# A change to a kernel

A Trainium2 kernel in raw Bass. Each change is traced through the code before it is run; then its result is given, and at the end why.

## The inputs

The reference program's inputs, by name, type and shape:

~~~text
x: float32 [32, 64, 128, 128]
L0_conv_W_Q: float32 [8, 64, 8]
L0_conv_W_K: float32 [8, 64, 8]
L0_conv_W_V: float32 [8, 64, 8]
L0_conv_W_O: float32 [64, 64]
L0_conv_ffn1_w: float32 [64, 64]
L0_conv_ffn1_b: float32 [64]
L0_conv_ffn2_w: float32 [64, 64]
L0_conv_ffn2_b: float32 [64]
L0_conv_g1: float32 [64]
L0_conv_b1: float32 [64]
L0_conv_g2: float32 [64]
L0_conv_b2: float32 [64]
L1_conv_norm1_g: float32 [64]
L1_conv_norm1_b: float32 [64]
L1_conv_fgn_l1_w: float32 [32, 128]
L1_conv_fgn_dw_w: float32 [32, 1, 3, 3]
L1_conv_fgn_gc_w: float32 [32, 32]
L1_conv_fgn_gc_b: float32 [32]
L1_conv_fgn_head_w: float32 [1152, 32]
L1_conv_fgn_head_b: float32 [1152]
L1_conv_norm2_g: float32 [64]
L1_conv_norm2_b: float32 [64]
L1_conv_ffn1_w: float32 [128, 64]
L1_conv_ffn_dw_w: float32 [128, 1, 3, 3]
L1_conv_se1_w: float32 [32, 128]
L1_conv_se1_b: float32 [32]
L1_conv_se2_w: float32 [128, 32]
L1_conv_se2_b: float32 [128]
L1_conv_ffn2_w: float32 [64, 128]
L1_conv_ffn2_b: float32 [64]
~~~

## The kernel

This version passes the check below. Parts that the changes do not touch are left out, as marked.

~~~python
from contextlib import ExitStack
import concourse.bass as bass
from concourse import mybir
F32 = mybir.dt.float32
F32R = mybir.dt.float32r
ALU = mybir.AluOpType
ACT = mybir.ActivationFunctionType
X = mybir.AxisListType.X
P = 128
C = 64
H = W = 128
KX = W // 2 + 1
KG = 33
NH, HD = 8, 8
RPC = 4
CH = RPC * W
NCH = (H // 2) // RPC
NY = 32
FG = 32
NQ = 4
QY = H // NQ
KR = 5
NK = KX // KR
FN = KR * QY
T9 = 9
PI = 3.1415925025939941
HALF_PI = 1.5707963267948966
TINY = 1e-30
SET_LN_EXP = 6
SET_SIGMOID = 2
HEAD_W1H2, HEAD_B1, HEAD_B2, HEAD_W1H1, HEAD_W2H1 = 0, FG, FG + 1, 2 * FG, 3 * FG
HEAD_GROUPS = (HEAD_W1H2, HEAD_W1H1, HEAD_W2H1)
VECS = ["g1", "b1", "f1b", "f2b", "g2", "b2", "n1g", "n1b", "n2g", "n2b", "ob", "gcb", "se2b",
        "se1b", "gate_mul", "gate_add", "minus_b2", "eps", "half_pi", "three", "tiny_mag", "tiny", "se2b3", "f2c"]
NLOADED = VECS.index("eps")
def build(nc, x, vec, tabs, wqkv, wo, f1t, f2, l1t, dwt, gct, head, head_b, w1t, d9, se1t, se2t, w2t, ones, out):
    n_img = x.shape[0]
    ctx = ExitStack()
    with ctx:
        def sb(name, n, parts=P, dtype=F32):
            return ctx.enter_context(nc.sbuf_tensor(name, [parts, n], dtype))
        def sem(name):
            return ctx.enter_context(nc.semaphore(name))
        TB = sb("tables", 3 * P + 130 + 3 * 256 + P)
        o = [0]
        def tab(n):
            o[0] += n
            return TB[:, o[0] - n:o[0]]
        IDN, CEN, ONE = tab(P), tab(P), tab(P)
        DFTW = tab(130)
        DRE, DIM = tab(256), tab(256)
        ICS = tab(256)
        IFW = tab(P)
        V = sb("vectors", len(VECS))
        WQ = sb("w_qkv", 3 * 2 * C)
        WO = sb("w_o", P)
        W1 = sb("w_ffn1", P)
        W2 = sb("w_ffn2", P)
        LW = sb("w_local", NQ * P)
        DW = sb("w_dw", T9)
        GC = sb("w_gate", P)
        HW = sb("w_head", T9 * P)
        NEGI = sb("neg_identity", P, dtype=F32R)
        CW1 = sb("w_conv1", T9 * P, dtype=F32R)
        CW2 = sb("w_conv2", T9 * P, dtype=F32R)
        PR = sb("parts", T9 * P + 2 * FN + 4 * FN, dtype=F32R)
        SE1 = sb("w_se1", FG)
        SE2 = sb("w_se2", P, FG)
        WF = sb("w_out", 2 * P)
        SM = sb("small", 64)
        XC = sb("x_chan", NCH * CH)
        AR = sb("arena", 35844)
        PS = ctx.enter_context(nc.psum_tensor("ps", [P, 8, 512], F32))
        def vec_of(name, parts=P):
            i = VECS.index(name)
            return V[0:parts, i:i + 1]
        def area(off, n):
            return AR[:, off:off + n]
        XP1 = area(0, 8192)
        o[0] = 8192
        def part(n):
            o[0] += n
            return area(o[0] - n, n)
        PROD = part(RPC * 2 * 512)
        PV = [part(RPC * 2 * 512) for _ in range(2)]
        QS = [part(RPC * 384) for _ in range(2)]
        XN = [part(CH) for _ in range(4)]
        SC, EX, PB, OS, Y0, Y1 = (part(CH) for _ in range(6))
        SQ = [part(CH) for _ in range(3)]
        RS = [part(CH) for _ in range(3)]
        XH = [part(CH) for _ in range(3)]
        XT = part(CH)
        MX, SU, RI = part(C), part(C), part(C)
        AF = area(8192, 2 * KG * P)
        RE, IM, MG, TT = (area(16640 + i * KG * H, KG * H) for i in range(4))
        MPW = H + 2
        MP = area(0, (KX + 2) * MPW)
        LPW = QY + 2
        LP = area(8710, (KX + 2) * LPW)
        AC, UU = area(31200, KX * QY), area(13068, KX * QY)
        LOC = area(16640, NQ * KX * QY)
        HWG = PR[:, 0:T9 * P]
        MXF = [PR[:, T9 * P + i * FN:T9 * P + (i + 1) * FN] for i in range(2)]
        LOCP = [PR[:, T9 * P + (2 + i) * FN:T9 * P + (3 + i) * FN] for i in range(4)]
        FMP = area(24960, KX * H)
        PD = [area(8710 + i * T9 * FN, T9 * FN) for i in range(4)]
        EE = [area(14470, T9 * FN), area(33280, T9 * FN)]
        DEN = [area(15910 + i * FN, FN) for i in range(2)]
        RDN = [area(34720 + i * FN, FN) for i in range(4)]
        LSUM, GMUL = SM[:, 40:45], SM[:, 45:46]
        FM2, FP2 = area(0, KG * H), area(4224, KG * H)
        SN, CO = area(8448, KG * H), area(12672, KG * H)
        ZA, ZB = area(16896, C * P), area(25088, C * P)
        BF = area(0, C * P)
        XPW = W + 2
        XP = area(0, (H + 2) * XPW)
        HID = area(16900, H * W)
        o[0] = 33284
        SQE = part(CH)
        RSE = SQE
        XNE = [part(CH) for _ in range(2)]
        XW = [PR[:, i * 6 * XPW:(i + 1) * 6 * XPW] for i in range(2)]
        UE = [part(CH) for _ in range(2)]
        OB = [area(i * CH, CH) for i in range(2)]
        WS = area(2 * CH, 2 * P)
        SUMH = SM[:, 8:8 + NY]
# ... lines 127 to 129 left out
        WN = area((2 * T9 + 1) * P, P)
# ... lines 131 to 168 left out
        s_scores = sem("s_scores")
        s_score_max = sem("s_score_max")
        s_exp_sum = sem("s_exp_sum")
        s_exp_sum_inv = sem("s_exp_sum_inv")
        s_probs = sem("s_probs")
        s_dft_w_made = sem("s_dft_w_made")
        s_dft_h_copied = sem("s_dft_h_copied")
        s_dft_h_made = sem("s_dft_h_made")
        s_mag_squared = sem("s_mag_squared")
        s_re_im_squares = sem("s_re_im_squares")
        s_mag_ln = sem("s_mag_ln")
        s_mag = sem("s_mag")
        s_im_abs = sem("s_im_abs")
        s_phase_den_ln = sem("s_phase_den_ln")
        s_im_factor = sem("s_im_factor")
        s_phase_den = sem("s_phase_den")
        s_mag_done = sem("s_mag_done")
        s_half_tan = sem("s_half_tan")
        s_half_angle = sem("s_half_angle")
        s_phase_den_inv = sem("s_phase_den_inv")
        s_im_sign = sem("s_im_sign")
        s_borders_zeroed = sem("s_borders_zeroed")
        s_phase_done = sem("s_phase_done")
        s_spectrum_padded = sem("s_spectrum_padded")
# ... lines 193 to 251 left out
        s_vec_constants = sem("s_vec_constants")
# ... lines 253 to 259 left out
        def bank(b, n=512, off=0):
            return PS[:, b, off:off + n]
        lay3 = lambda a, n: a.rearrange("p (a b) -> p a b", b=n)
        def later(n, least=1):
            return not isinstance(n, int) or n >= least
        SUM_FIRST, SUM_THEN = (0, 1), (2, 3)
        QKV_BANK = (2, 3, 0, 2)
# ... lines 267 to 302 left out
            def sum_values(rows):
                pvv = PV[u % 2].rearrange("p (m r c) -> p r m c", r=RPC, m=NH)
                for r in rows:
                    for m in range(NH // 2):
                        i = pe.matmul(bank(4, W, r * W), pvv[:, r, m], IDN, start=(r == 0 and m == 0),
                                      stop=(r == RPC - 1 and m == NH // 2 - 1), skip_group_check=True)
                return i
# ... lines 310 to 343 left out
        def rstd(act, im, k, src, dst, var, last_read, ln, done):
            act.wait_ge(var, im * NCH + k + 1)
            if later(k):
                act.wait_ge(last_read, im * NCH + k)
            act.activation(dst, src, ACT.Ln, bias=vec_of("eps")).then_inc(ln, 1)
            act.wait_ge(ln, im * NCH + k + 1)
            act.activation(dst, dst, ACT.Exp, scale=-0.5).then_inc(done, 1)
        def a_act(act, im, k, u, live):
# ... lines 352 to 379 left out
            def take_qkv(rows):
                qsv = QS[u % 2].rearrange("p (j r c) -> p r j c", j=3, r=RPC)
                for r in rows:
                    act.wait_ge(s_qkv_made, im * (NCH * RPC) + RPC * k + r + 1)
                    act.activation(qsv[:, r], bank(QKV_BANK[r], 384).rearrange("p (j c) -> p j c", j=3),
                                   ACT.Copy).then_inc(s_qkv_copied, 1)
# ... lines 386 to 399 left out
            if ff:
                act.wait_ge(s_centred3, im * NCH + k - 2)
                act.activation(SQ[2], bank(7), ACT.Square).then_inc(s_square3, 1)
            if at:
                act.wait_ge(s_attn_projected, im * NCH + k - 1)
                act.activation(Y0, bank(5), ACT.Relu).then_inc(s_attn_relu, 1)
        def a_dve(dve, im, k, u, live):
            qk, sm, _, ff, nm, _ = live
            if sm:
# ... lines 409 to 411 left out
                if later(kk):
                    dve.wait_ge(s_score_exp, im * NCH + kk)
                dve.tensor_reduce(SC, lay3(PROD, HD), X, ALU.add).then_inc(s_scores, 1)
            if qk:
                dve.wait_ge(s_rstd1, im * NCH + k + 1)
                if later(k):
                    dve.wait_ge(s_normed1, im * NCH + k)
                dve.scalar_tensor_tensor(out=XH[0], in0=bank(0), scalar=vec_of("g1"), in1=RS[0],
                                         op0=ALU.mult, op1=ALU.mult).then_inc(s_scaled1, 1)
            if sm:
                kk = k - 1
                dve.wait_ge(s_scores, im * NCH + kk + 1)
                dve.tensor_reduce(MX, sc, X, ALU.max).then_inc(s_score_max, 1)
                dve.wait_ge(s_score_max, im * NCH + kk + 1)
                dve.tensor_tensor(sc, sc, MX.unsqueeze(2).broadcast_to([P, C, NH]), ALU.subtract).then_inc(s_scores_shifted, 1)
            if nm:
                kk = k - 4
# ... lines 429 to 431 left out
                dve.scalar_tensor_tensor(out=XH[2], in0=bank(7), scalar=vec_of("n1g"), in1=RS[2],
                                         op0=ALU.mult, op1=ALU.mult).then_inc(s_scaled3, 1)
            if sm:
                kk = k - 1
                ex = lay3(EX, NH)
                dve.wait_ge(s_score_exp, im * NCH + kk + 1)
                dve.tensor_reduce(SU, ex, X, ALU.add).then_inc(s_exp_sum, 1)
                dve.wait_ge(s_exp_sum, im * NCH + kk + 1)
                dve.reciprocal(RI, SU).then_inc(s_exp_sum_inv, 1)
                dve.wait_ge(s_exp_sum_inv, im * NCH + kk + 1)
                if later(kk):
                    dve.wait_ge(s_pv_products, im * NCH + kk)
                dve.tensor_tensor(lay3(PB, NH), ex, RI.unsqueeze(2).broadcast_to([P, C, NH]), ALU.mult).then_inc(s_probs, 1)
            if ff:
                kk = k - 3
# ... lines 447 to 449 left out
                dve.scalar_tensor_tensor(out=XH[1], in0=bank(6), scalar=vec_of("f2c"), in1=RS[1],
                                         op0=ALU.add, op1=ALU.mult).then_inc(s_scaled2, 1)
                dve.wait_ge(s_scaled2, im * NCH + kk + 1)
                dve.scalar_tensor_tensor(out=XH[1], in0=XH[1], scalar=vec_of("g2"), in1=XC[:, bass.ds(kk * CH, CH)],
                                         op0=ALU.mult, op1=ALU.add).then_inc(s_residual_added, 1)
            if qk:
                q = QS[u % 2].rearrange("p (j g n d) -> p j g n d", j=3, g=2 * RPC, n=NH)
# ... lines 457 to 461 left out
                dve.tensor_tensor(pr, q[:, 0].unsqueeze(3).broadcast_to(shape),
                                  q[:, 1].unsqueeze(2).broadcast_to(shape), ALU.mult).then_inc(s_qk_products, 1)
        def a_pool(pool, im, k, u, live):
            if live[1]:
                kk = k - 1
                pool.wait_ge(s_probs, im * NCH + kk + 1)
                if later(kk, 2):
                    pool.wait_ge(s_attn_summed, im * NCH + kk - 1)
                v = QS[(u - 1) % 2].rearrange("p (j r s m d) -> p j r s m d", j=3, r=RPC, s=2, m=NH)[:, 2]
                pb = PB.rearrange("p (r s n m) -> p r s n m", r=RPC, s=2, n=NH)
# ... lines 472 to 477 left out
                i.then_inc(s_pv_products, 1)
                pool.wait_ge(s_pv_products, im * NCH + kk + 1)
                n = NH // 2 * CH
                pool.tensor_tensor(tile_[:, 0:n], tile_[:, 0:n], tile_[:, n:2 * n], ALU.add).then_inc(s_pv_halved, 1)
        def pipeline(eng, stage, im):
            live = lambda k: tuple(0 <= k - j < NCH for j in range(6))
            for k in range(8):
                stage(eng, im, k, k % 4, live(k))
            with eng.Fori(2, NCH // 4) as k4:
                for u in range(4):
                    stage(eng, im, k4 * 4 + u, u, (True,) * 6)
            for k in range(NCH, NCH + 5):
                stage(eng, im, k, k % 4, live(k))
        B1 = [(i, min(3, C - i)) for i in range(0, C, 3)]
        B2 = [(i, min(4, KG - i)) for i in range(0, KG, 4)]
        NB1, NB2 = len(B1), len(B2)
        GP = 3
        NP = NB2 // GP
        PIECES = [(B2[GP * p][0], sum(n for _, n in B2[GP * p:GP * p + GP])) for p in range(NP)]
        af = AF.rearrange("p (r k m) -> p r k m", r=2, k=KG)
        afc = AF.rearrange("p (r k g c) -> p r k g c", r=2, k=KG, g=2)
        def piece(a, p):
            return a[:, PIECES[p][0] * H:(PIECES[p][0] + PIECES[p][1]) * H]
        def b_pe(pe, im):
            pe.wait_ge(s_pixels_copied, (im + 1) * NCH)
# ... lines 503 to 508 left out
                                  stop=(j == n - 1), skip_group_check=True)
                i.then_inc(s_dft_w_made, 1)
            pe.wait_ge(s_dft_w_copied[0], (im + 1) * (NB1 // 2))
            pe.wait_ge(s_dft_w_copied[1], (im + 1) * (NB1 // 2))
            for g, (k0, n) in enumerate(B2):
                if g >= 4:
                    pe.wait_ge(s_dft_h_copied, im * NB2 + g - 3)
                for j in range(n):
                    a, b = af[:, 0, k0 + j], af[:, 1, k0 + j]
                    for ri in range(2):
                        dst = bank(2 * (g % 4) + ri, H, j * H)
                        pe.matmul(dst, a, DRE[:, ri * H:(ri + 1) * H], start=(j == 0), stop=False,
                                  skip_group_check=True)
                        i = pe.matmul(dst, b, DIM[:, ri * H:(ri + 1) * H], start=False, stop=(j == n - 1),
                                      skip_group_check=True)
                i.then_inc(s_dft_h_made, 1)
        def b1_evac(eng, im, me, copy):
            for g, (c0, n) in enumerate(B1):
                if g % 2 == me:
                    eng.wait_ge(s_dft_w_made, im * NB1 + g + 1)
                    src = bank(g % 4, n * 130).rearrange("p (c r k) -> p r k c", c=n, r=2)
                    for h in range(2):
                        i = copy(afc[:, :, :, h, c0:c0 + n], src[:, :, 32 * h:32 * h + KG])
                    i.then_inc(s_dft_w_copied[me], 1)
        def b_act(act, im):
            b1_evac(act, im, 0, lambda o_, i_: act.activation(o_, i_, ACT.Copy))
            def power(dst, src, p, expo, bias, ready, ln, done):
                act.wait_ge(ready, im * NP + p + 1)
                act.activation(piece(dst, p), piece(src, p), ACT.Ln, bias=vec_of(bias)).then_inc(ln, 1)
                act.wait_ge(ln, im * NP + p + 1)
                act.activation(piece(dst, p), piece(dst, p), ACT.Exp, scale=expo).then_inc(done, 1)
            def magnitude(p):
                power(MG, MG, p, 0.5, "tiny", s_mag_squared, s_mag_ln, s_mag)
            def absolute(p):
                act.wait_ge(s_mag_squared, im * NP + p + 1)
                act.activation(piece(TT, p), piece(IM, p), ACT.Abs).then_inc(s_im_abs, 1)
            def inverse(p):
                power(TT, TT, p, -1.0, "tiny", s_phase_den, s_phase_den_ln, s_phase_den_inv)
            for g, (k0, n) in enumerate(B2):
                act.wait_ge(s_dft_h_made, im * NB2 + g + 1)
                act.activation(RE[:, k0 * H:(k0 + n) * H], bank(2 * (g % 4), n * H), ACT.Copy)
                act.activation(IM[:, k0 * H:(k0 + n) * H], bank(2 * (g % 4) + 1, n * H), ACT.Copy).then_inc(s_dft_h_copied, 1)
                if g % GP == GP - 1:
                    p = g // GP
                    act.wait_ge(s_dft_h_copied, im * NB2 + g + 1)
                    act.activation(piece(MG, p), piece(RE, p), ACT.Square)
                    act.activation(piece(TT, p), piece(IM, p), ACT.Square).then_inc(s_re_im_squares, 1)
                elif g % GP == 0 and g:
                    absolute(g // GP - 1)
                    magnitude(g // GP - 1)
                elif g % GP == 1 and g > 1:
                    inverse(g // GP - 1)
            absolute(NP - 1)
            magnitude(NP - 1)
            inverse(NP - 1)
            for p in range(NP):
                act.wait_ge(s_im_sign, im * NP + p + 1)
                act.activation(piece(IM, p), piece(IM, p), ACT.Copy, scale=-4.0).then_inc(s_im_factor, 1)
            for p in range(NP):
                act.wait_ge(s_phase_den, im * NP + p + 1)
                act.activation(piece(MG, p), piece(MG, p), ACT.Identity, bias=vec_of("tiny_mag")).then_inc(s_mag_done, 1)
                act.wait_ge(s_half_tan, im * NP + p + 1)
                act.activation(piece(RE, p), piece(RE, p), ACT.Arctan).then_inc(s_half_angle, 1)
        def b_dve(dve, im):
            b1_evac(dve, im, 1, lambda o_, i_: dve.tensor_copy(o_, i_))
            def sums(p):
                dve.wait_ge(s_re_im_squares, im * NP + p + 1)
                dve.tensor_tensor(piece(MG, p), piece(MG, p), piece(TT, p), ALU.add).then_inc(s_mag_squared, 1)
            def denominator(p):
                dve.wait_ge(s_im_abs, im * NP + p + 1)
                dve.tensor_scalar(piece(IM, p), piece(IM, p), 0.0, 0.5, ALU.is_ge, ALU.subtract).then_inc(s_im_sign, 1)
                dve.wait_ge(s_mag, im * NP + p + 1)
                dve.tensor_tensor(piece(TT, p), piece(TT, p), piece(MG, p), ALU.add).then_inc(s_phase_den, 1)
            def half_tan(p):
                dve.wait_ge(s_phase_den_inv, im * NP + p + 1)
                dve.scalar_tensor_tensor(out=piece(RE, p), in0=piece(RE, p), scalar=TINY, in1=piece(TT, p),
                                         op0=ALU.add, op1=ALU.mult).then_inc(s_half_tan, 1)
            for p in range(NP):
                sums(p)
                denominator(p)
                half_tan(p)
            dve.wait_ge(s_dft_h_made, (im + 1) * NB2)
            dve.memset(mp[:, 0:KX + 2:KX + 1, :], 0.0).then_inc(s_borders_zeroed, 1)
            dve.memset(mp[:, 1:KX + 1, 0:MPW:MPW - 1], 0.0).then_inc(s_borders_zeroed, 1)
            dve.memset(lp[:, 0:KX + 2:KX + 1, :], 0.0).then_inc(s_borders_zeroed, 1)
            for p in range(NP):
                dve.wait_ge(s_half_angle, im * NP + p + 1)
                dve.wait_ge(s_im_factor, im * NP + p + 1)
                dve.scalar_tensor_tensor(out=piece(RE, p), in0=piece(RE, p), scalar=0.5 * HALF_PI, in1=piece(IM, p),
                                         op0=ALU.subtract, op1=ALU.mult).then_inc(s_phase_done, 1)
        mp = MP.rearrange("p (k y) -> p k y", y=MPW)
        lp = LP.rearrange("p (k y) -> p k y", y=LPW)
        xpv = XP.rearrange("p (r c) -> p r c", c=XPW)
        def b_sync(sp, im):
            sp.wait_ge(s_dft_h_made, (im + 1) * NB2)
            for p, (k0, n) in enumerate(PIECES):
                for lo, src, ready in ((0, MG, s_mag_done), (C, RE, s_phase_done)):
                    sp.wait_ge(ready, im * NP + p + 1)
                    v = lay3(src, H)
                    k1 = max(k0, 1)
                    sp.dma_start(mp[lo:lo + C, 1 + k0:1 + k0 + n, 1:1 + H], v[0:C, k0:k0 + n]).then_inc(s_spectrum_padded, 16)
                    sp.dma_start(mp[lo:lo + C, 33 + k1:33 + k0 + n, 1:1 + H], v[C:P, k1:k0 + n]).then_inc(s_spectrum_padded, 16)
        C1R = 13
        NC1 = KX // C1R
        def c_pe(pe, im):
            pe.wait_ge(s_spectrum_padded, (im + 1) * (64 * NP))
            pe.wait_ge(s_borders_zeroed, (im + 1) * 3)
            for g in range(NC1):
# ... lines 617 to 625 left out
        CUT = [0] + [C1R * (g + 1) - 1 for g in range(NC1 - 1)] + [KX]
        FIRST = 3
        def cut(a, g):
            return a[:, CUT[g] * QY:CUT[g + 1] * QY]
        def c_act(act, im):
            load_set(act, SET_SIGMOID)
            for g in range(NC1 + 1):
                if g < NC1:
                    act.wait_ge(s_local_made, im * NC1 + g + 1)
                    act.activation(lp[:, 1 + g * C1R:1 + (g + 1) * C1R], lay3(bank(g % 2, C1R * LPW), LPW),
                                   ACT.Copy).then_inc(s_local_copied, 1)
                if g >= 1:
                    act.wait_ge(s_dw_taps, (im * NC1 + g) * T9)
                    act.activation(cut(UU, g - 1), cut(AC, g - 1), ACT.Relu, bias=vec_of("three")).then_inc(s_local_relu3, 1)
            act.wait_ge(s_gate_logit, im + 1)
            act.activation(SM[:, 1:2], bank(2, 1), ACT.Sigmoid, bias=vec_of("gcb"),
                           scale=1.0 / (6 * KX * H)).then_inc(s_gate, 1)
            act.wait_ge(s_gate_factor, im + 1)
            act.activation(HWG, HW[:, :], ACT.Copy, scale=GMUL).then_inc(s_head_part1, 1)
        def c_dve(dve, im):
            dve.wait_ge(s_borders_zeroed, (im + 1) * 3)
            a3 = lay3(AC, QY)
            def swish(g):
                dve.wait_ge(s_local_relu3, im * NC1 + g + 1)
                dve.scalar_tensor_tensor(out=cut(AC, g), in0=cut(UU, g), scalar=6.0, in1=cut(AC, g), op0=ALU.min,
                                         op1=ALU.mult, accum_out=LSUM[:, g:g + 1]).then_inc(s_local_swish, 1)
            for g in range(NC1):
                dve.wait_ge(s_local_copied, im * NC1 + g + 1)
                k0, k1 = CUT[g], CUT[g + 1]
                for t in range(T9):
                    src = lp[:, k0 + t % 3:k1 + t % 3, t // 3:t // 3 + QY]
                    w = DW[:, t:t + 1]
                    if t == 0:
                        dve.tensor_scalar(a3[:, k0:k1], src, w, None, ALU.mult).then_inc(s_dw_taps, 1)
                    else:
                        dve.wait_ge(s_dw_taps, (im * NC1 + g) * T9 + t)
                        dve.scalar_tensor_tensor(out=a3[:, k0:k1], in0=src, scalar=w, in1=a3[:, k0:k1], op0=ALU.mult,
                                                 op1=ALU.add).then_inc(s_dw_taps, 1)
                if g >= 1:
                    swish(g - 1)
            swish(NC1 - 1)
            dve.wait_ge(s_local_swish, (im + 1) * NC1)
            dve.tensor_reduce(SM[:, 0:1], LSUM, X, ALU.add).then_inc(s_local_sum, 1)
            dve.wait_ge(s_gate, im + 1)
            dve.tensor_scalar(GMUL, SM[:, 1:2], vec_of("gate_mul"), vec_of("gate_add"), ALU.mult,
                              ALU.add).then_inc(s_gate_factor, 1)
            dve.wait_ge(s_head_part1, im + 1)
            r = slice(HEAD_W2H1, HEAD_W2H1 + FG)
            dve.scalar_tensor_tensor(out=HWG[r], in0=HW[r, :], scalar=SM[r, 45:46], in1=HWG[r],
                                     op0=ALU.mult, op1=ALU.subtract).then_inc(s_head_gated, 1)
        MOVES = (3 * NQ * 16 + 16, 3 * NQ * 16)
        def c_sync(sp, im):
            loc = LOC.rearrange("p (q k) -> p q k", q=NQ)
            for half, (g0, g1) in enumerate(((0, FIRST), (FIRST, NC1))):
                sp.wait_ge(s_local_swish, im * NC1 + g1)
                cols = slice(CUT[g0] * QY, CUT[g1] * QY)
                for q in range(NQ):
                    for row in HEAD_GROUPS:
                        sp.dma_start(loc[row:row + FG, q, cols],
                                     AC[q * FG:(q + 1) * FG, cols]).then_inc(s_local_moved[half], 16)
                if half == 0:
                    sp.dma_start(LOC[HEAD_B1:HEAD_B2 + 1, :], ones).then_inc(s_local_moved[0], 16)
        NF = NQ * NK
        def at(n_g, n_q, lag, full):
            if not full and not 0 <= n_g * NQ + n_q - lag < NF:
                return None
            g, q = n_g + (n_q - lag) // NQ, (n_q - lag) % NQ
            return g, q, g * NQ + q
        def logits(q):
            return PS[:, 3 * (q % 2):3 * (q % 2) + 3, 0:3 * FN].rearrange("p b (t n) -> p b t n", t=3)
        def head_in(g, q):
            return LOC.rearrange("p (q k) -> p q k", q=NQ)[:, q, bass.ds(g * FN, FN)]
# ... lines 698 to 788 left out
        def filter_loop(eng, stage, im):
            for g in range(2):
                for q in range(NQ):
                    stage(eng, im, g, q, False)
            with eng.Fori(2, NK) as g:
                for q in range(NQ):
                    stage(eng, im, g, q, True)
            for q in range(4):
                stage(eng, im, NK, q, False)
        TG = [(0, 1)] + [(k, min(4, 32 - k)) for k in range(1, 32, 4)] + [(32, 1)]
        NT = 2 * len(TG)
        za, zb = (a.rearrange("p (c k) -> p c k", k=P) for a in (ZA, ZB))
        bfc = BF.rearrange("p (h s c) -> p s h c", h=H // 2, s=2)
        def e_sync(sp, im):
            sp.wait_ge(s_filtered, (im + 1) * NF)
            f = lay3(FMP, H)
            for src, dst in ((f[0:C], FM2), (f[C:P], FP2)):
                for g in range(2):
                    sp.dma_start(lay3(dst, H)[g * C:(g + 1) * C], src[:, 32 * g:32 * g + KG]).then_inc(s_filtered_moved, 16)
# ... lines 808 to 841 left out
        def e_zcopy(im, me, eng, n, real, k0, m, emit):
            src = bank(n % 4, m * P).rearrange("p (t g c) -> p g c t", t=m, g=2)
            first = (real and me == 0) or (not real and me == 1)
            off = k0 if first else 64 + k0
            todo = []
            for g in range(2):
                if not first and ((k0 == 0 and g == 0) or (k0 == 32 and g == 1)):
                    continue
                todo.append(((za, zb)[me][:, :, off + 32 * g:off + 32 * g + m], src[:, g]))
            for j, (dst, sr) in enumerate(todo):
                i = emit(dst, sr, real)
            i.then_inc(s_spec_copied[me], 1)
# ... lines 854 to 895 left out
        def e_pool(pool, im):
            pool.wait_ge(s_sin_made, im + 1)
            pool.wait_ge(s_filtered_moved, (im + 1) * 64)
            pool.tensor_tensor(SN, SN, FM2, ALU.mult).then_inc(s_im_made, 1)
        def convs(k):
            if isinstance(k, int):
                first = [(max(2 * k - 7, 0), k - 3)] if 3 <= k <= NCH + 3 else []
                second = [(2 * k - 6, k + 13)] if 4 <= k <= NCH + 2 else []
                return first, second
            return [(k * 2 - 7, k - 3)], [(k * 2 - 6, k + 13)]
        def first_bank(m, u):
            return 0 if isinstance(m, int) and m == 0 else (2 * u - 7) % 4
        def f_pe(pe, im):
            def conv(m, mu, y):
                if later(m, 4):
                    pe.wait_ge(s_hidden_done, im * NY + m - 3)
                pe.wait_ge(s_rows_made, im * NY + m + 1)
                for t in range(T9):
                    src = lay3(XW[mu % 2], XPW)[:, t // 3:t // 3 + 4, t % 3:t % 3 + W]
                    for w in (CW2, CW1):
                        i = pe.matmul(bank(2 + mu % 4), w[:, t * P:(t + 1) * P], src,
                                      start=(t == 0 and w is CW2), stop=(t == T9 - 1 and w is CW1))
                i.then_inc(s_conv_made, 1)
# ... lines 919 to 945 left out
            def project(k, u):
                for h in range(2):
                    i = pe.matmul(bank(u), WS[:, h * P:(h + 1) * P], HID[:, bass.ds(k * CH + h * (H * W // 2), CH)],
                                  start=(h == 0), stop=(h == 1))
                i.then_inc(s_projected, 1)
# ... lines 951 to 957 left out
            def relu3(m, mu):
                act.wait_ge(s_conv_made, im * NY + m + 1)
                if later(m, 2):
                    act.wait_ge(s_hidden_done, im * NY + m - 1)
                act.activation(UE[mu % 2], bank(2 + mu % 4), ACT.Relu, bias=vec_of("three")).then_inc(s_conv_relu3, 1)
            def part1(m, mu, y):
                if later(m, 2):
                    act.wait_ge(s_conv_made, im * NY + m - 1)
                act.activation(lay3(XW[mu % 2], XPW), xpv[:, bass.ds(y * 4, 6), :], ACT.Copy).then_inc(s_rows_part1, 1)
            def moved(k, u, rnd):
                r = rnd - 1 if u < 1 else rnd
                act.wait_ge(s_rows_moved[(u - 1) % 4], (im * (NCH // 4) + r + 1) * 64)
# ... lines 970 to 1008 left out
        def f_dve(dve, im):
            def swish(m, mu, y):
                dve.wait_ge(s_conv_relu3, im * NY + m + 1)
                dve.scalar_tensor_tensor(out=HID[:, bass.ds(y * CH, CH)], in0=UE[mu % 2], scalar=6.0,
                                         in1=bank(2 + mu % 4), op0=ALU.min, op1=ALU.mult,
                                         accum_out=SM[:, bass.ds(m + 8, 1)]).then_inc(s_hidden_done, 1)
            def part2(m, mu, y):
                hi = slice(C, P)
                dve.wait_ge(s_rows_part1, im * NY + m + 1)
                rows = lay3(XW[mu % 2], XPW)[hi]
                dve.tensor_tensor(rows, xpv[hi, bass.ds(y * 4, 6), :], rows, ALU.subtract).then_inc(s_rows_made, 1)
# ... lines 1020 to 1051 left out
            def add_out(k, u, j=0):
                dve.wait_ge(s_projected, im * NCH + k + 1)
                if not isinstance(k, int):
                    dve.wait_ge(s_written[u], (im * (NCH // 2) + j) * 32)
                dve.scalar_tensor_tensor(out=OB[u], in0=bank(u), scalar=vec_of("ob"),
                                         in1=XC[:, bass.ds(k * CH, CH)], op0=ALU.add, op1=ALU.add).then_inc(s_out_ready, 1)
            add_out(0, 0)
            add_out(1, 1)
# ... lines 1060 to 1073 left out
            def store(k, u):
                sp.wait_ge(s_out_ready, im * NCH + k + 1)
                for h in range(2):
                    sp.dma_start(xo[bass.ds(im, 1), h, :, bass.ds(k * CH, CH)].squeeze(0),
                                 OB[u][h * C:(h + 1) * C]).then_inc(s_written[u], 16)
# ... lines 1079 to 1090 left out
        def x_load(sp, im, j):
            for h in range(2):
                sp.dma_start(XC[h * C:(h + 1) * C, bass.ds(j * 2 * CH, 2 * CH)],
                             xi[bass.ds(im, 1), h, :, bass.ds(j * 2 * CH, 2 * CH)].squeeze(0)).then_inc(s_x_loaded, 16)
        def load_set(act, n):
            tables[0] += 1
            act.add_instruction(mybir.InstLoadActFuncSet(
                name=f"I-{900000 + tables[0]}", act_func_set_id=n, engine=mybir.EngineType.Activation,
                ins=[], outs=[]))
# ... lines 1100 to 1124 left out
        N_W = len(list(weight_loads())) * 16
        block = ctx.enter_context(nc.Block())
        @block.sync
        def _(sp):
            sp.wait_ge(s_weights_zeroed, 8)
            for dst, src in weight_loads():
                sp.dma_start(dst, src).then_inc(s_weights_loaded, 16)
            sp.wait_ge(s_weights_made, 9)
            with sp.Fori(0, NCH // 2) as j:
                x_load(sp, 0, j)
            def image(im, more):
                b_sync(sp, im)
                c_sync(sp, im)
                e_sync(sp, im)
                f_sync(sp, im, more)
            if n_img > 1:
                with sp.Fori(0, n_img - 1) as im:
                    image(im, True)
            image(n_img - 1, False)
            for u in range(2):
                sp.wait_ge(s_written[u], n_img * NCH * 16)
        @block.gpsimd
        def _(pool):
            for t in (WQ, WO, W1, LW, WF, HW, GC):
                pool.memset(t[:, :], 0.0).then_inc(s_weights_zeroed, 1)
            pool.memset(WN, 0.0).then_inc(s_weights_zeroed, 1)
            for i, v in enumerate((1e-5, HALF_PI, 3.0, 1e-8, TINY)):
                pool.memset(V[:, NLOADED + i:NLOADED + i + 1], v).then_inc(s_vec_constants, 1)
            with pool.Fori(0, n_img) as im:
                pipeline(pool, a_pool, im)
                filter_loop(pool, d_pool, im)
                e_pool(pool, im)
        @block.tensor
        def _(pe):
            pe.wait_ge(s_weights_loaded, N_W)
            pe.matmul(bank(0, P), WN, CEN, start=True, stop=True)
            pe.matmul(bank(0, 1, P), CEN, vec_of("f2b"), start=True, stop=True).then_inc(s_ffn2_folded, 1)
            pe.wait_ge(s_weights_made, 9)
            with pe.Fori(0, n_img) as im:
                pipeline(pe, a_pe, im)
                b_pe(pe, im)
                c_pe(pe, im)
                pe.wait_ge(s_head_gated, im + 1)
                filter_loop(pe, d_pe, im)
                e_pe(pe, im)
                f_pe(pe, im)
        @block.scalar
        def _(act):
            act.wait_ge(s_weights_loaded, N_W)
            act.wait_ge(s_vec_constants, 5)
            act.wait_ge(s_weights_made, 9)
            with act.Fori(0, n_img) as im:
                load_set(act, SET_LN_EXP)
                pipeline(act, a_act, im)
                b_act(act, im)
                c_act(act, im)
                load_set(act, SET_LN_EXP)
                act.wait_ge(s_local_moved[0], (im + 1) * MOVES[0])
                filter_loop(act, d_act, im)
                e_act(act, im)
                load_set(act, SET_LN_EXP)
                f_act(act, im)
        @block.vector
        def _(dve):
            dve.wait_ge(s_weights_loaded, N_W)
            dve.wait_ge(s_vec_constants, 5)
            taps = lambda a: a.rearrange("p (t k) -> p t k", t=T9)
            dve.tensor_tensor(taps(W9), W1D.unsqueeze(1).broadcast_to([P, T9, P]), taps(D9), ALU.mult).then_inc(s_weights_made, 1)
            dve.wait_ge(s_weights_made, 1)
            dve.tensor_copy(CW1[:, :], W9).then_inc(s_weights_made, 1)
            dve.wait_ge(s_weights_made, 2)
            dve.tensor_tensor(CW2[:, :], W9, CW1[:, :], ALU.subtract).then_inc(s_weights_made, 1)
            dve.tensor_scalar(vec_of("se2b3"), vec_of("se2b"), 3.0, None, ALU.add).then_inc(s_weights_made, 1)
            dve.tensor_scalar(NEGI[:, :], IDN, -1.0, None, ALU.mult).then_inc(s_weights_made, 1)
            r = slice(HEAD_B1, HEAD_B1 + FG)
            dve.tensor_copy(PR[r, 0:T9 * P], HW[r, :]).then_inc(s_weights_made, 1)
            dve.wait_ge(s_weights_made, 5 + 1)
            dve.scalar_tensor_tensor(out=HW[r, :], in0=PR[r, 0:T9 * P], scalar=vec_of("minus_b2")[r], in1=HW[r, :],
                                     op0=ALU.mult, op1=ALU.add).then_inc(s_weights_made, 1)
            dve.wait_ge(s_ffn2_folded, 1)
            dve.tensor_copy(W2[:, :], bank(0, P)).then_inc(s_weights_made, 1)
            dve.tensor_copy(vec_of("f2c"), bank(0, 1, P)).then_inc(s_weights_made, 1)
            with dve.Fori(0, n_img) as im:
                pipeline(dve, a_dve, im)
                b_dve(dve, im)
                c_dve(dve, im)
                dve.wait_ge(s_local_moved[0], (im + 1) * MOVES[0])
                filter_loop(dve, d_dve, im)
                e_dve(dve, im)
                f_dve(dve, im)
# ... lines 1215 to 1219 left out
    def trig(a, b, f):
        m = np.outer(a, b) % P
        t = f(2 * np.pi * np.arange(P) / P)
        t[np.abs(t) < 1e-12] = 0
        return t[m]
    cw, sw = trig(n, k, np.cos), trig(n, k, np.sin)
    ch, sh = trig(n, n, np.cos), trig(n, n, np.sin)
    mult = np.where((k == 0) | (k == KX - 1), 1.0, 2.0)[:, None]
# ... lines 1228 to 1230 left out
def kernel(**inputs):
# ... lines 1232 to 1237 left out
    twice = lambda v: np.tile(v, 2)
    def head_rows(v):
        rows = np.zeros(P, v.dtype)
        for row in HEAD_GROUPS:
            rows[row:row + FG] = v
        return rows
    bias_rows = np.zeros(P, np.float32)
    bias_rows[[HEAD_B1, HEAD_B2]] = 1
    minus_b2 = np.zeros(P, np.float32)
    minus_b2[HEAD_B2] = -1
    vec = np.stack([twice(l0("g1")), twice(l0("b1")), twice(l0("ffn1_b")), twice(l0("ffn2_b")), twice(l0("g2")),
                    twice(l0("b2")), twice(l1("norm1_g")), twice(l1("norm1_b")), twice(l1("norm2_g")),
                    twice(l1("norm2_b")), twice(l1("ffn2_b")), head_rows(l1("fgn_gc_b")), l1("se2_b"),
                    np.tile(l1("se1_b"), NQ), head_rows(np.full(FG, 1 / 6, np.float32)), bias_rows, minus_b2], 1)
# ... lines 1252 to 1273 left out
    args = [nc.dram_tensor(k, v.shape, mybir.dt.from_np(v.dtype), kind="ExternalInput").ap() for k, v in arrays.items()]
    out = nc.dram_tensor("out_dram", a["x"].shape, F32, kind="ExternalOutput").ap()
# ... lines 1276 to 1279 left out
~~~

## The check

Each version is built for the chip and then run in the instruction-level simulator with its race detector on. The run must end, and the outputs must be finite and agree with the reference within bounds. A version can fail by a data race, a semaphore race, a deadlock, NaN or inf, wrong values, a read of memory that it has not written, or a refusal by the build. The simulator fills memory that was never written with NaN and refuses most reads of bytes that still belong to an earlier tile. The race detector takes semaphore waits and drains, with what follows from them, as order. Queue order serves between TensorE's matmuls and transposes, except in the row-tile case below; on another engine it does not order a compute instruction's write after an earlier compute instruction's read, whatever the distance. It also counts as data races, when nothing orders them, two engines on one PSUM bank and 32-partition quadrant, reads included; two matmuls from different row tiles of one tiling mode into one bank and quadrant; and two Pool instructions in which different Q7 cores both read or both write the same 16 partitions, the cores being counted from each operand's start partition. A wait on an engine's compute instruction covers its earlier compute instructions. Most reads of SBUF or PSUM bytes last written under another tensor's name are refused, padding included.

## Change 1, to the kernel above

~~~diff
--- before.py
+++ after.py
@@ -31,7 +31,7 @@
 HEAD_W1H2, HEAD_B1, HEAD_B2, HEAD_W1H1, HEAD_W2H1 = 0, FG, FG + 1, 2 * FG, 3 * FG
 HEAD_GROUPS = (HEAD_W1H2, HEAD_W1H1, HEAD_W2H1)
 VECS = ["g1", "b1", "f1b", "f2b", "g2", "b2", "n1g", "n1b", "n2g", "n2b", "ob", "gcb", "se2b",
-        "se1b", "gate_mul", "gate_add", "minus_b2", "eps", "half_pi", "three", "tiny_mag", "tiny", "se2b3", "f2c"]
+        "se1b", "gate_mul", "gate_add", "minus_b2", "eps", "half_pi", "three", "tiny_mag", "tiny", "minus4", "se2b3", "f2c"]
 NLOADED = VECS.index("eps")
 def build(nc, x, vec, tabs, wqkv, wo, f1t, f2, l1t, dwt, gct, head, head_b, w1t, d9, se1t, se2t, w2t, ones, out):
     n_img = x.shape[0]
@@ -172,17 +172,22 @@
         s_exp_sum_inv = sem("s_exp_sum_inv")
         s_probs = sem("s_probs")
         s_dft_w_made = sem("s_dft_w_made")
-        s_dft_h_copied = sem("s_dft_h_copied")
         s_dft_h_made = sem("s_dft_h_made")
         s_mag_squared = sem("s_mag_squared")
-        s_re_im_squares = sem("s_re_im_squares")
+        s_re_copied = sem("s_re_copied")
+        s_im_copied = sem("s_im_copied")
+        s_re_square = sem("s_re_square")
+        s_im_square = sem("s_im_square")
+        s_im_square_last = sem("s_im_square_last")
         s_mag_ln = sem("s_mag_ln")
         s_mag = sem("s_mag")
         s_im_abs = sem("s_im_abs")
         s_phase_den_ln = sem("s_phase_den_ln")
         s_im_factor = sem("s_im_factor")
+        s_im_factor_last = sem("s_im_factor_last")
         s_phase_den = sem("s_phase_den")
         s_mag_done = sem("s_mag_done")
+        s_mag_done_last = sem("s_mag_done_last")
         s_half_tan = sem("s_half_tan")
         s_half_angle = sem("s_half_angle")
         s_phase_den_inv = sem("s_phase_den_inv")
@@ -491,9 +496,9 @@
         B1 = [(i, min(3, C - i)) for i in range(0, C, 3)]
         B2 = [(i, min(4, KG - i)) for i in range(0, KG, 4)]
         NB1, NB2 = len(B1), len(B2)
-        GP = 3
-        NP = NB2 // GP
-        PIECES = [(B2[GP * p][0], sum(n for _, n in B2[GP * p:GP * p + GP])) for p in range(NP)]
+        ENDS = (NB2 // 2, NB2 - 2, NB2)
+        NP = len(ENDS)
+        PIECES = [(B2[a][0], sum(n for _, n in B2[a:b])) for a, b in zip((0,) + ENDS, ENDS)]
         af = AF.rearrange("p (r k m) -> p r k m", r=2, k=KG)
         afc = AF.rearrange("p (r k g c) -> p r k g c", r=2, k=KG, g=2)
         def piece(a, p):
@@ -512,7 +517,8 @@
             pe.wait_ge(s_dft_w_copied[1], (im + 1) * (NB1 // 2))
             for g, (k0, n) in enumerate(B2):
                 if g >= 4:
-                    pe.wait_ge(s_dft_h_copied, im * NB2 + g - 3)
+                    pe.wait_ge(s_re_copied, im * NB2 + g - 3)
+                    pe.wait_ge(s_im_copied, im * NB2 + g - 3)
                 for j in range(n):
                     a, b = af[:, 0, k0 + j], af[:, 1, k0 + j]
                     for ri in range(2):
@@ -544,35 +550,44 @@
                 act.activation(piece(TT, p), piece(IM, p), ACT.Abs).then_inc(s_im_abs, 1)
             def inverse(p):
                 power(TT, TT, p, -1.0, "tiny", s_phase_den, s_phase_den_ln, s_phase_den_inv)
+            def re_square(p):
+                act.wait_ge(s_re_copied, im * NB2 + ENDS[p])
+                act.activation(piece(MG, p), piece(RE, p), ACT.Square).then_inc(s_re_square, 1)
             for g, (k0, n) in enumerate(B2):
                 act.wait_ge(s_dft_h_made, im * NB2 + g + 1)
-                act.activation(RE[:, k0 * H:(k0 + n) * H], bank(2 * (g % 4), n * H), ACT.Copy)
-                act.activation(IM[:, k0 * H:(k0 + n) * H], bank(2 * (g % 4) + 1, n * H), ACT.Copy).then_inc(s_dft_h_copied, 1)
-                if g % GP == GP - 1:
-                    p = g // GP
-                    act.wait_ge(s_dft_h_copied, im * NB2 + g + 1)
-                    act.activation(piece(MG, p), piece(RE, p), ACT.Square)
-                    act.activation(piece(TT, p), piece(IM, p), ACT.Square).then_inc(s_re_im_squares, 1)
-                elif g % GP == 0 and g:
-                    absolute(g // GP - 1)
-                    magnitude(g // GP - 1)
-                elif g % GP == 1 and g > 1:
-                    inverse(g // GP - 1)
-            absolute(NP - 1)
-            magnitude(NP - 1)
-            inverse(NP - 1)
+                act.activation(RE[:, k0 * H:(k0 + n) * H], bank(2 * (g % 4), n * H), ACT.Copy).then_inc(s_re_copied, 1)
+                if g == ENDS[0] - 1:
+                    re_square(0)
+                elif g == ENDS[0]:
+                    absolute(0)
+                    magnitude(0)
+                elif g == ENDS[1] - 1:
+                    inverse(0)
+                    re_square(1)
+                elif g == ENDS[1]:
+                    absolute(1)
+                    magnitude(1)
+            re_square(2)
+            act.wait_ge(s_im_copied, (im + 1) * NB2)
+            act.activation(piece(TT, 2), piece(IM, 2), ACT.Square).then_inc(s_im_square_last, 1)
+            absolute(2)
+            magnitude(2)
+            inverse(1)
+            inverse(2)
+            act.activation(piece(MG, 2), piece(MG, 2), ACT.Identity, bias=vec_of("tiny_mag")).then_inc(s_mag_done_last, 1)
+            act.wait_ge(s_im_sign, (im + 1) * NP)
+            act.activation(piece(IM, 2), piece(IM, 2), ACT.Copy, scale=-4.0).then_inc(s_im_factor_last, 1)
             for p in range(NP):
-                act.wait_ge(s_im_sign, im * NP + p + 1)
-                act.activation(piece(IM, p), piece(IM, p), ACT.Copy, scale=-4.0).then_inc(s_im_factor, 1)
-            for p in range(NP):
-                act.wait_ge(s_phase_den, im * NP + p + 1)
-                act.activation(piece(MG, p), piece(MG, p), ACT.Identity, bias=vec_of("tiny_mag")).then_inc(s_mag_done, 1)
                 act.wait_ge(s_half_tan, im * NP + p + 1)
                 act.activation(piece(RE, p), piece(RE, p), ACT.Arctan).then_inc(s_half_angle, 1)
         def b_dve(dve, im):
             b1_evac(dve, im, 1, lambda o_, i_: dve.tensor_copy(o_, i_))
             def sums(p):
-                dve.wait_ge(s_re_im_squares, im * NP + p + 1)
+                dve.wait_ge(s_re_square, im * NP + p + 1)
+                if p < NP - 1:
+                    dve.wait_ge(s_im_square, im * (NP - 1) + p + 1)
+                else:
+                    dve.wait_ge(s_im_square_last, im + 1)
                 dve.tensor_tensor(piece(MG, p), piece(MG, p), piece(TT, p), ALU.add).then_inc(s_mag_squared, 1)
             def denominator(p):
                 dve.wait_ge(s_im_abs, im * NP + p + 1)
@@ -583,27 +598,54 @@
                 dve.wait_ge(s_phase_den_inv, im * NP + p + 1)
                 dve.scalar_tensor_tensor(out=piece(RE, p), in0=piece(RE, p), scalar=TINY, in1=piece(TT, p),
                                          op0=ALU.add, op1=ALU.mult).then_inc(s_half_tan, 1)
-            for p in range(NP):
-                sums(p)
-                denominator(p)
-                half_tan(p)
+            for g, (k0, n) in enumerate(B2):
+                dve.wait_ge(s_dft_h_made, im * NB2 + g + 1)
+                dve.tensor_copy(IM[:, k0 * H:(k0 + n) * H], bank(2 * (g % 4) + 1, n * H)).then_inc(s_im_copied, 1)
+                if g == ENDS[0]:
+                    sums(0)
+                elif g == ENDS[1] - 1:
+                    denominator(0)
+                elif g == ENDS[1]:
+                    half_tan(0)
+                    sums(1)
+            sums(2)
+            denominator(1)
+            denominator(2)
+            half_tan(1)
+            half_tan(2)
             dve.wait_ge(s_dft_h_made, (im + 1) * NB2)
             dve.memset(mp[:, 0:KX + 2:KX + 1, :], 0.0).then_inc(s_borders_zeroed, 1)
             dve.memset(mp[:, 1:KX + 1, 0:MPW:MPW - 1], 0.0).then_inc(s_borders_zeroed, 1)
             dve.memset(lp[:, 0:KX + 2:KX + 1, :], 0.0).then_inc(s_borders_zeroed, 1)
             for p in range(NP):
                 dve.wait_ge(s_half_angle, im * NP + p + 1)
-                dve.wait_ge(s_im_factor, im * NP + p + 1)
+                if p < NP - 1:
+                    dve.wait_ge(s_im_factor, im * (NP - 1) + p + 1)
+                else:
+                    dve.wait_ge(s_im_factor_last, im + 1)
                 dve.scalar_tensor_tensor(out=piece(RE, p), in0=piece(RE, p), scalar=0.5 * HALF_PI, in1=piece(IM, p),
                                          op0=ALU.subtract, op1=ALU.mult).then_inc(s_phase_done, 1)
+        def b_pool(pool, im):
+            whole = lambda name, p: vec_of(name).broadcast_to([P, PIECES[p][1] * H])
+            for p in range(NP - 1):
+                pool.wait_ge(s_im_copied, im * NB2 + ENDS[p])
+                pool.tensor_tensor(piece(TT, p), piece(IM, p), piece(IM, p), ALU.mult).then_inc(s_im_square, 1)
+                pool.wait_ge(s_phase_den, im * NP + p + 1)
+                pool.tensor_tensor(piece(MG, p), piece(MG, p), whole("tiny_mag", p), ALU.add).then_inc(s_mag_done, 1)
+                pool.tensor_tensor(piece(IM, p), piece(IM, p), whole("minus4", p), ALU.mult).then_inc(s_im_factor, 1)
         mp = MP.rearrange("p (k y) -> p k y", y=MPW)
         lp = LP.rearrange("p (k y) -> p k y", y=LPW)
         xpv = XP.rearrange("p (r c) -> p r c", c=XPW)
         def b_sync(sp, im):
             sp.wait_ge(s_dft_h_made, (im + 1) * NB2)
-            for p, (k0, n) in enumerate(PIECES):
-                for lo, src, ready in ((0, MG, s_mag_done), (C, RE, s_phase_done)):
-                    sp.wait_ge(ready, im * NP + p + 1)
+            for lo, src in ((0, MG), (C, RE)):
+                for p, (k0, n) in enumerate(PIECES):
+                    if src is RE:
+                        sp.wait_ge(s_phase_done, im * NP + p + 1)
+                    elif p < NP - 1:
+                        sp.wait_ge(s_mag_done, im * (NP - 1) + p + 1)
+                    else:
+                        sp.wait_ge(s_mag_done_last, im + 1)
                     v = lay3(src, H)
                     k1 = max(k0, 1)
                     sp.dma_start(mp[lo:lo + C, 1 + k0:1 + k0 + n, 1:1 + H], v[0:C, k0:k0 + n]).then_inc(s_spectrum_padded, 16)
@@ -1148,10 +1190,11 @@
             for t in (WQ, WO, W1, LW, WF, HW, GC):
                 pool.memset(t[:, :], 0.0).then_inc(s_weights_zeroed, 1)
             pool.memset(WN, 0.0).then_inc(s_weights_zeroed, 1)
-            for i, v in enumerate((1e-5, HALF_PI, 3.0, 1e-8, TINY)):
+            for i, v in enumerate((1e-5, HALF_PI, 3.0, 1e-8, TINY, -4.0)):
                 pool.memset(V[:, NLOADED + i:NLOADED + i + 1], v).then_inc(s_vec_constants, 1)
             with pool.Fori(0, n_img) as im:
                 pipeline(pool, a_pool, im)
+                b_pool(pool, im)
                 filter_loop(pool, d_pool, im)
                 e_pool(pool, im)
         @block.tensor
@@ -1171,7 +1214,7 @@
         @block.scalar
         def _(act):
             act.wait_ge(s_weights_loaded, N_W)
-            act.wait_ge(s_vec_constants, 5)
+            act.wait_ge(s_vec_constants, 6)
             act.wait_ge(s_weights_made, 9)
             with act.Fori(0, n_img) as im:
                 load_set(act, SET_LN_EXP)
@@ -1187,7 +1230,7 @@
         @block.vector
         def _(dve):
             dve.wait_ge(s_weights_loaded, N_W)
-            dve.wait_ge(s_vec_constants, 5)
+            dve.wait_ge(s_vec_constants, 6)
             taps = lambda a: a.rearrange("p (t k) -> p t k", t=T9)
             dve.tensor_tensor(taps(W9), W1D.unsqueeze(1).broadcast_to([P, T9, P]), taps(D9), ALU.mult).then_inc(s_weights_made, 1)
             dve.wait_ge(s_weights_made, 1)
~~~

### Trace

1. The hunks in order.
   - `VECS` gains `"minus4"` after `"tiny"`, so `V` goes from 24 to 25 columns.
   - `s_dft_h_copied` and `s_re_im_squares` go. `s_re_copied`, `s_im_copied`, `s_re_square`, `s_im_square` and three `_last` semaphores come, a net of five.
   - `GP` gives way to `ENDS`, which alters `PIECES`.
   - `b_pe` waits on two copy semaphores.
   - `b_act` loses the IM copies and part of the squares, factors and magnitude adds.
   - `b_dve` takes the IM copies (odd PSUM banks) and a new order.
   - `b_pool` is new and touches TT, MG, IM and V.
   - `b_sync` sends all of MG first, then RE.
   - The Pool preamble makes a sixth constant, ACT and DVE wait for 6, and Pool calls `b_pool`.

2. Shapes. `B2` has starts 0,4,...,32, so `NB2` = 9 and the last n is 1. `ENDS` = (4,7,9), `NP` = 3. `PIECES` = (0,16), (16,12), (28,5), a cover of 33 rows. `64 * NP` = 192 in `c_pe` still equals 3 pieces × 4 DMAs × 16. In `b_sync` the last piece fills rows 29..33 and 61..65 of `mp`, while the first starts its upper rows at 34 because `k1` = 1. No row is written twice, and none is missed.

3. Constants. `NLOADED` = 17 (`eps`), and the values land in columns 17..22: 1e-5, HALF_PI, 3.0, 1e-8, TINY, -4.0. `minus4` is column 22, matching. `se2b3` and `f2c` are found by name in 23 and 24. Space, in bytes per partition: AR 143376, XC 32768, TB 5640, V 100, WQ 1536, WO+W1+W2 1536, LW 2048, DW 36, GC 512, HW 4608, NEGI 512, CW1+CW2 9216, PR 8448, SE1 128, SE2 512, WF 1024, SM 256. The sum is 212256. The Trainium skill's SBUF page puts usable space at about 208 KiB, so only some 550 to 600 remain; rounding each tensor to 32 bytes adds 96. Any allocation in the omitted lines cannot be added here; the growth itself is 4 bytes, or 32 rounded.

4. Does Pool read `V` before its own memset has landed? `b_pool` has no wait on `s_vec_constants`. But its first wait, `pool.wait_ge(s_im_copied, ...)`, is met by DVE copies behind `dve.wait_ge(s_vec_constants, 6)`. The path memset, DVE, Pool closes it. The operand is a step-0 broadcast of an SBUF column; all Pool operands are SBUF, so the rule that GpSimd cannot touch PSUM holds.

5. PSUM. Group g puts RE in bank 2*(g%4) and IM in the next. ACT reads only even banks, DVE only odd ones, so those two never meet. PE at g=4 waits both counts to 1, at g=8 to 5: each is the group that used the banks four earlier. The first four groups follow both `s_dft_w_copied` waits of 11, which cover ACT's and DVE's earlier PSUM reads. Later `c_pe` waits `s_borders_zeroed`, behind DVE's odd-bank reads, and `s_spectrum_padded`, which needs the Arctans behind ACT's even-bank reads.

6. Deadlock, image 0.
   - ACT g=3: `re_square(0)` at re_copied 4. Pool: im_copied 4, squares TT0, im_square 1.
   - DVE g=4: copy, then `sums(0)`, mag_squared 1. ACT g=4: `absolute(0)`, `magnitude(0)`. PE needed only copies of group 0 for g=4.
   - DVE g=6: copy (im_copied 7), `denominator(0)`, phase_den 1. ACT g=6: `inverse(0)`, then `re_square(1)`.
   - Pool: phase_den 1, adds to MG0, scales IM0, then im_copied 7 is already there, so im_square 2.
   - DVE g=7: copy, `half_tan(0)` on phase_den_inv 1, `sums(1)` on re_square 2 and im_square 2. ACT g=7: `absolute(1)`, `magnitude(1)`.
   - Group 8: PE needs both copies at 5. ACT then does `re_square(2)` at 9, the TT2 square at im_copied 9, and waits mag_squared 3. DVE's `sums(2)` needs re_square 3 and im_square_last 1, both issued by ACT ahead of its wait. DVE's denominators take s_mag 2 and 3; ACT's inverses take phase_den 2 and 3; the half tangents follow. No cycle appears.

7. Can increments from different engines meet one wait? Pool raises `s_im_square`, `s_im_factor`, `s_mag_done` twice per image, and waits use `im * (NP - 1) + p + 1`. ACT raises the `_last` ones once, waited at `im + 1`. `s_im_copied` is DVE's, `s_re_copied` ACT's. Each has one raiser.

8. TT and IM. Pool's square reads IM after `s_im_copied`. DVE overwrites IM in `denominator(p)`; before that `sums(p)` waited `s_im_square`, and `s_im_abs` covers ACT's Abs read. Pool's later `IM * -4` waits `s_phase_den`, raised after `s_im_sign` on DVE, so the sign write is covered, and Pool's own earlier read is ordered through DVE. TT: Pool writes, DVE reads in `sums`, ACT's Abs overwrites after `s_mag_squared`, DVE adds after `s_im_abs`. For piece 2 the same chain runs from `s_im_square_last`.

9. MG and RE. Pool's MG add follows `s_phase_den`, by which DVE has read MG and had waited `s_mag`. ACT's Identity on piece 2 follows `inverse(2)`, whose Ln waits phase_den 3; this also orders it after ACT's Exp. RE: the Square's read precedes DVE's `half_tan`, since `s_phase_den_inv` covers earlier ACT work; Arctan follows `s_half_tan`; the final product waits `s_half_angle` and the right factor semaphore. All Pool operands start at partition 0, so each core keeps its own 16 partitions.

10. Is the arena free when Pool and DVE begin writing? TT is 29312..33536 over SQ, RS, XH and XT; IM is 20864..25088 over QS and XN. Both writers follow `s_dft_h_made`, behind PE's pixel wait and both evacuations; ACT wrote there on that same wait earlier. Part of `a_pe` is omitted, so the Pool-to-PE wait on `s_pv_halved` is unseen. Afterwards AC overlaps TT, but DVE reaches it after every TT use. LOC's DMA comes after `s_local_swish`, behind `s_spectrum_padded`, hence after the reads of RE and IM.

11. Values. The sign stays ±0.5 scaled by -4, the square is x·x in fp32, and the add is 1e-8 as before. Ln and Exp all precede the Arctans, as formerly. `b_sync` waits MG by `s_mag_done` 1, 2 then `s_mag_done_last`, and RE by `s_phase_done` 1..3. Removed semaphores have no printed user left.

12. Weighing. No fault was found in the printed lines. The riskiest new access is Pool's in-place `IM * -4` beside DVE and ACT; `pool.wait_ge(s_phase_den, im * NP + p + 1)` closes it. What remains is the tight SBUF total and the omitted lines. The forecast is that the version will pass.

Verdict before the run: it passes the check (chance of passing: 90 in 100).

### Result

The version passed the check.

## Why change 1 passed

A near version failed with a semaphore race:

~~~text
SemaphoreRace: Activation (I-4877) increments semaphore 156:s_mag_done from 2 to 3 and is not ordered after SP (I-143)'s wait for it >= 2, which can be met by Pool (I-992) (incremented it to 2) and also by this update: on hardware the wait may pass after either.
~~~

From that version to this one (the hunks that bear on the fault; 3 others are left out):

~~~diff
--- before.py
+++ after.py
@@ -184,6 +185,8 @@
         s_phase_den_ln = sem("s_phase_den_ln")
         s_im_factor = sem("s_im_factor")
+        s_im_factor_last = sem("s_im_factor_last")
         s_phase_den = sem("s_phase_den")
         s_mag_done = sem("s_mag_done")
+        s_mag_done_last = sem("s_mag_done_last")
         s_half_tan = sem("s_half_tan")
         s_half_angle = sem("s_half_angle")
@@ -567,12 +570,12 @@
             re_square(2)
             act.wait_ge(s_im_copied, (im + 1) * NB2)
-            act.activation(piece(TT, 2), piece(IM, 2), ACT.Square).then_inc(s_im_square, 1)
+            act.activation(piece(TT, 2), piece(IM, 2), ACT.Square).then_inc(s_im_square_last, 1)
             absolute(2)
             magnitude(2)
             inverse(1)
             inverse(2)
-            act.activation(piece(MG, 2), piece(MG, 2), ACT.Identity, bias=vec_of("tiny_mag")).then_inc(s_mag_done, 1)
+            act.activation(piece(MG, 2), piece(MG, 2), ACT.Identity, bias=vec_of("tiny_mag")).then_inc(s_mag_done_last, 1)
             act.wait_ge(s_im_sign, (im + 1) * NP)
-            act.activation(piece(IM, 2), piece(IM, 2), ACT.Copy, scale=-4.0).then_inc(s_im_factor, 1)
+            act.activation(piece(IM, 2), piece(IM, 2), ACT.Copy, scale=-4.0).then_inc(s_im_factor_last, 1)
             for p in range(NP):
                 act.wait_ge(s_half_tan, im * NP + p + 1)
@@ -630,7 +639,12 @@
         def b_sync(sp, im):
             sp.wait_ge(s_dft_h_made, (im + 1) * NB2)
-            for lo, src, ready in ((0, MG, s_mag_done), (C, RE, s_phase_done)):
+            for lo, src in ((0, MG), (C, RE)):
                 for p, (k0, n) in enumerate(PIECES):
-                    sp.wait_ge(ready, im * NP + p + 1)
+                    if src is RE:
+                        sp.wait_ge(s_phase_done, im * NP + p + 1)
+                    elif p < NP - 1:
+                        sp.wait_ge(s_mag_done, im * (NP - 1) + p + 1)
+                    else:
+                        sp.wait_ge(s_mag_done_last, im + 1)
                     v = lay3(src, H)
                     k1 = max(k0, 1)
~~~

The version holds because every semaphore that Pool raises in the spectrum stage has Pool as its only raiser. The easiest place to break is `s_mag_done`. Pool adds to MG for pieces 0 and 1 after `s_phase_den` reaches 1 and 2. ACT's Identity on piece 2 comes after `inverse(2)`, which waits for `s_phase_den` 3. Nothing makes ACT wait for Pool's add on piece 1.

In the near version both raised `s_mag_done`, and SP's wait for piece 1 was `>= 2`. Pool's first increment plus ACT's could meet it while Pool's second was still to come, so the DMA could read piece 1 of MG too early. The message names that pair: Pool (I-992) increments to 2, and Activation (I-4877) from 2 to 3 is not ordered after SP (I-143)'s wait.

Here ACT raises `s_mag_done_last`, and SP takes piece 2 from `sp.wait_ge(s_mag_done_last, im + 1)`. `s_mag_done` then rises by two per image, matching `im * (NP - 1) + p + 1`. The rule comes from the message: an increment that could also meet a wait must be ordered after it, or after the increments that the wait counts. `s_im_factor` likely had the same fault in the near version (not run by itself).

On a chip. No chip run of this version is shown, and a pass in the simulator leaves that open.

The trace in hindsight. The forecast was right. Step 7 decided it: each new semaphore has one raiser, and the waits count two per image for Pool's three and one for each of ACT's `_last` ones. Steps 8 and 9 give the data order behind it. Step 3's 212256 bytes and 96 for rounding are correct, as are step 2's piece rows. The pass settles for the build the SBUF room that step 3 left open, and for the simulator the ordering on `s_pv_halved` that step 10 could not see because part of `a_pe` is left out. The trace did not single out `s_mag_done` as the riskiest place; it named Pool's in-place `IM * -4`.

To carry over. When work on some pieces moves to another engine, check each semaphore that both engines would raise: with increments of 1, as here, an intermediate wait is safe only if the other engine's increment, where the wait does not count it, is ordered after it or after the increments that it counts; otherwise a cure, taken here, is to give each engine its own semaphore and its own count per image.
